# A change to a kernel

A Trainium2 kernel in Tile for eight cores. Each change is traced through the code before it is run; then its result is given, and at the end why.

## The inputs

From the reference program:

~~~python
kernel_name = 'mk_pixart_resid_d1_seqx_r8_8ba66b'
~~~

The reference program's inputs, by name, type and shape, before any split over the cores:

~~~text
x: bfloat16 [128, 64, 128]
cond_1024: bfloat16 [128, 128]
ctx_1024: bfloat16 [128, 64, 128]
L0_xcond_attn1_wq: bfloat16 [128, 1024]
L0_xcond_attn1_wk: bfloat16 [128, 1024]
L0_xcond_attn1_wv: bfloat16 [128, 1024]
L0_xcond_attn1_wo: bfloat16 [1024, 128]
L0_xcond_attn1_bo: bfloat16 [128]
L0_xcond_attn2_wq: bfloat16 [128, 1024]
L0_xcond_attn2_wk: bfloat16 [128, 1024]
L0_xcond_attn2_wv: bfloat16 [128, 1024]
L0_xcond_attn2_wo: bfloat16 [1024, 128]
L0_xcond_attn2_bo: bfloat16 [128]
L0_xcond_ff_w1: bfloat16 [128, 1024]
L0_xcond_ff_b1: bfloat16 [1024]
L0_xcond_ff_w2: bfloat16 [512, 128]
L0_xcond_ff_b2: bfloat16 [128]
L0_xcond_norm1_w: bfloat16 [128, 256]
L0_xcond_norm1_b: bfloat16 [256]
L0_xcond_norm2_w: bfloat16 [128, 256]
L0_xcond_norm2_b: bfloat16 [256]
L0_xcond_norm3_w: bfloat16 [128, 256]
L0_xcond_norm3_b: bfloat16 [256]
L0_ffn_wqkv: bfloat16 [24, 128]
L0_ffn_w1: bfloat16 [8, 704, 128]
L0_ffn_w2: bfloat16 [8, 128, 352]
~~~

## The kernel

This version passes the check below. Lines that stand in the diff are not repeated here, as marked.

~~~python
import numpy as np
import concourse.bass as bass
import concourse.tile as tile
from concourse import mybir
from concourse.kernels.custom_comms import mesh
dt = mybir.dt
A = mybir.AluOpType
AF = mybir.ActivationFunctionType
AX = mybir.AxisListType
F32, F32R, F16, BF16, U32 = dt.float32, dt.float32r, dt.float16, dt.bfloat16, dt.uint32
NG, NE, NF = 4, 8, 352
EPS = 1e-5
FO = (0, 128, 224)
def input_shard_spec():
    s = (("core_a", "core_b", "hbm"), None, None)
    return {"x": s, "ctx_1024": s, "cond_1024": s[:2]}
def kernel(tc, ins, outs):
    nc = tc.nc
    out = outs[0]
    W = {k[len("L0_xcond_"):]: v for k, v in ins.items() if k.startswith("L0_xcond_")}
    x, cond, ctx = ins["x"], ins["cond_1024"], ins["ctx_1024"]
    xf = x[:, :, :].rearrange("b s d -> (b s) d")
    cf = ctx[:, :, :].rearrange("b s d -> (b s) d")
    import contextlib
    st = contextlib.ExitStack()
    with st:
        cp = st.enter_context(tc.tile_pool(name="const", bufs=1))
        gp = st.enter_context(tc.tile_pool(name="grp", bufs=2))
        sp = st.enter_context(tc.tile_pool(name="small", bufs=3))
        pp = st.enter_context(tc.tile_pool(name="ps", bufs=8, space=bass.MemoryType.PSUM))
        def psum(name="ps", dtype=F32, n=512):
# ... lines 32 to 39 stand in the diff
        condT = const([128, 16], BF16, "condT")
        nc.scalar.dma_start_transpose(out=condT[:], in_=cond[:, :])
        def wload(name, eng, shape=None, ap=None):
            t = const(shape or [128, 1024], BF16, name)
            eng.dma_start(out=t[:], in_=ap if ap is not None else W[name][:, :])
            return t
        nw, nb, wts, rows = {}, {}, {}, {}
        def load_norm(i, eng):
            nw[i] = wload(f"norm{i}_w", eng, [128, 256])
            nb[i] = wload(f"norm{i}_b", eng, [128, 2], W[f"norm{i}_b"][:].rearrange("(h p) -> p h", p=128))
        def load_row(nm, eng):
            rows[nm] = const([128, 128], BF16, "r" + nm)
            eng.dma_start(out=rows[nm][:], in_=W[nm][:].partition_broadcast(128))
        load_norm(1, nc.scalar)
        wvr = gp.tile([128, 2, 1024], BF16, name="wvr", tag="P")
        def load_attn(i, what):
            for c in what:
                if c == "v":
                    nc.sync.dma_start(out=wvr[:, i - 1], in_=W[f"attn{i}_wv"][:, :])
                elif c == "o":
                    wts["o", i] = wload(f"attn{i}_wo", nc.sync, [128, 8, 128], W[f"attn{i}_wo"][:, :].rearrange("(hp p) d -> p hp d", p=128))
                else:
                    wts[c, i] = wload(f"attn{i}_w{c}", nc.sync)
        load_attn(1, "k")
        load_attn(1, "q")
        load_attn(1, "v")
        nc.scalar.dma_start(out=x0[:, 2:], in_=xr[:, 2:])
        load_row("attn1_bo", nc.sync)
        load_attn(1, "o")
        ctxT = const([128, 1024], BF16, "ctxT")
        KB = [const([128, 2, 8, 2, 64, 4], BF16, "KB0")]
        VB = [const([128, 2, 2, 4, 2, 64, 4], BF16, "VB0")]
        K2B = [KB[0][:, i].bitcast(F16) for i in range(2)]
        V2B = [VB[0][:, i].bitcast(F16) for i in range(2)]
        flat = lambda t: t[:].rearrange("p a b c k d -> p (a b c k d)").bitcast(F32)
# ... lines 75 to 85 stand in the diff
            for h in range(2):
                nc.tensor.matmul(ps[:, h * 16:h * 16 + 16], lhsT=nw[i][:, h * 128:h * 128 + 128], rhs=condT[:], start=True, stop=True)
            e = const([128, 2, 16], F32, f"emb{i}")
            b1 = const([128, 2], F32, f"embb{i}")
            nc.gpsimd.tensor_copy(b1[:], nb[i][:])
            nc.gpsimd.tensor_scalar(b1[:, 0:1], b1[:, 0:1], 1.0, None, A.add)
# ... lines 92 to 112 stand in the diff
            ps = psum("nT")
            for i, n in enumerate(tiles):
                nc.tensor.transpose(ps[:, i * 128:(i + 1) * 128], n[:], ident[:])
            return ps
        def adaln(g, which, ps):
            e = emb[which]
            sc = e[:, 0, g * 4:g * 4 + 4]
            sh = e[:, 1, g * 4:g * 4 + 4]
            v = lambda ap: ap.rearrange("p (b q) -> p b q", b=4)
            t1 = sp.tile([128, 256], F32, name="t1", tag="t1", bufs=2)
# ... lines 123 to 132 stand in the diff
        def two(ap):
            return ap.rearrange("p (c q) -> p c q", c=2)
        wvp = {}
        def permute_wv(i, eng):
            wvp[i] = const([128, 2, 2, 64, 4], BF16, f"wvp{i}")
            wr = wvr[:, i - 1].rearrange("d (b a h x) -> d h b x a", b=2, a=4, h=2)
            for h2 in range(2):
                for hb in range(2):
                    eng.tensor_copy(wvp[i][:, h2, hb], wr[:, h2, hb])
        def wv_half(i, h2):
            return wvp[i][:, h2].rearrange("d b x a -> d (b x a)")
        def kperm(ap):
            return ap.rearrange("p c k b -> p c b k")
        def stat(ap):
            return ap.rearrange("p s k -> p (s k)")
        def residual_bias(g, row, extra=None):
            r = sp.tile([128, 2, 128], F32, name="resb", tag="resb", bufs=3)
            for i in range(2):
                t = g * 2 + i
                nc.gpsimd.tensor_tensor(r[:, i, :], xl[:, t, :], rows[row][:], A.add)
                if extra is not None:
                    nc.gpsimd.tensor_tensor(r[:, i, :], r[:, i, :], extra[:, t, :], A.add)
            return r
        st8 = {}
        late = []
        def flush():
            while late:
# ... lines 160 to 270 stand in the diff
            b = slice(j * 64, j * 64 + 64)
            for hp in range(8):
                o = s[:, hp * 64:(hp + 1) * 64]
                if which == 1:
# ... lines 275 to 281 stand in the diff
            o = psum("o")
            for hp in range(8):
                rhs = P[:, j, hp * 64:(hp + 1) * 64]
                dst = o[:, hp * 64:(hp + 1) * 64]
                if which == 1:
                    for hl in range(2):
                        nc.tensor.matmul(dst, lhsT=stat(vb[:, hl, j % 2, j // 2 * 2 + hp // 4, :, :, hp % 4]), rhs=rhs, start=(hl == 0), stop=(hl == 1))
# ... lines 289 to 296 stand in the diff
            for j in range(4):
                s = score(which, g, j)
                nc.scalar.activation(e[:, j, :], s[:], AF.Exp, scale=0.125)
                if j:
                    zmm(j - 1)
                yield
            zmm(3)
            zs = sp.tile([8, 512], F32, name="zs", tag="zs", bufs=1)
# ... lines 305 to 314 stand in the diff
            OT = gp.tile([128, 2, 8, 256], BF16, name="OT", tag="OT")
            def norm(j):
                rb = psum("rb")
                nc.tensor.matmul(rb[:], lhsT=selb[:, j, :], rhs=r[:], start=True, stop=True)
                nc.vector.tensor_tensor(P[:, j, :], e[:, j, :].bitcast(F32), rb[:], A.mult)
            def value(j):
                o = pv(which, g, j, P)
                ov = o[:].rearrange("p (h q) -> p h q", h=8)
                split(OT[:, 0, :, j * 64:j * 64 + 64], OT[:, 1, :, j * 64:j * 64 + 64], ov)
            def proj(i):
                ps = psum("y")
                w = wts["o", which]
                for hp in range(8):
                    for hl in range(2):
                        nc.tensor.matmul(ps[:, :128], lhsT=OT[:, hl, hp, i * 128:(i + 1) * 128], rhs=w[:, hp, :],
                                         start=(hp == 0 and hl == 0), stop=(hp == 7 and hl == 1))
                nc.vector.tensor_tensor(xl[:, g * 2 + i, :], ps[:, :128], st8["res", which, g][:, i, :], A.add)
            norm(0)
            norm(1)
            yield
            value(0)
            norm(2)
            yield
            value(1)
            norm(3)
            yield
            value(2)
            proj(0)
            yield
            value(3)
            yield
            proj(1)
        def ffn(g):
            t0 = g * 2
            hT, res = st8["hT", 3, g], st8["res", 3, g]
            Fh = gp.tile([128, 2, 4, 256], BF16, name="Fh", tag="P")
            for c in range(4):
# ... lines 352 to 403 stand in the diff
            nc.vector.tensor_reduce(zz[:, :, :8], tn[:], AX.X, A.add)
            nc.vector.tensor_reduce(zz[:, :, 8:], dn[:], AX.X, A.add)
            nc.vector.reciprocal(zz[:, :, :8], zz[:, :, :8])
            lg = sp.tile([128, 2, 8], F32, name="lg", tag="lg", bufs=2)
            nc.vector.tensor_tensor(lg[:], zz[:, :, :8], zz[:, :, 8:], A.mult)
            m8 = sp.tile([128, 2, 8], F32, name="m8", tag="m8", bufs=2)
            i8 = sp.tile([128, 2, 8], U32, name="i8", tag="i8", bufs=2)
# ... lines 411 to 416 stand in the diff
            nc.gpsimd.tensor_tensor(sc[:, :, 0], m8[:, :, 0], m8[:, :, 1], A.subtract)
# ... lines 418 to 461 stand in the diff
        def send(g):
            a = allf[:, g]
            mesh.tile_mesh_allgather_device(tc, a, fin[:, 2 * g:2 * g + 2].rearrange("p t d -> p (t d)"), "R p f -> S p R f",
                                            replica_groups=[list(range(8))])
            for i in range(2):
                eng = nc.sync if i else nc.scalar
                eng.dma_start(out=of[:, :, 2 * g + i], in_=a[:, :, i * 128:(i + 1) * 128])
        def run(gen, n=10 ** 6):
# ... lines 470 to 569 stand in the diff
~~~

## The check

Each version is built for the chip and then run in the instruction-level simulator with its race detector on. The run must end, and the outputs must be finite and agree with the reference within bounds. A version can fail by a data race, a semaphore race, a deadlock, NaN or inf, wrong values, a read of memory that it has not written, or a refusal by the build. The simulator fills memory that was never written with NaN and refuses most reads of bytes that still belong to an earlier tile. Tile gives a tile its slot at its first write; tiles of one tag take their slots in the order in which the code first writes them, while other ready work may be reordered; a deadlock over slots is found when the kernel is built.

## Change 1, to the kernel above

~~~diff
--- before.py
+++ after.py
@@ -32,8 +32,6 @@
             return pp.tile([128, n], dtype, name=name, tag="ps")
         def const(shape, dtype, name):
             return cp.tile(shape, dtype, name=name)
-        def pe_sem():
-            pass
         x0 = const([128, 8, 128], BF16, "x0")
         xr = xf.rearrange("(t p) d -> p t d", p=128)
         nc.sync.dma_start(out=x0[:, :2], in_=xr[:, :2])
@@ -75,11 +73,12 @@
         flat7 = lambda t: t[:].rearrange("p a b c d k e -> p (a b c d k e)").bitcast(F32)
         mhalf = const([128, 4], F32, "mhalf")
         nc.gpsimd.memset(mhalf[:], -0.5)
-        io = sp.tile([128, 128], dt.int32, name="io", tag="nrm")
+        io = sp.tile([128, 128], dt.int32, name="io", tag="ic", bufs=1)
         nc.gpsimd.iota(io[:], pattern=[[1, 128]], base=0, channel_multiplier=-1)
         ident = const([128, 128], F32, "ident")
         nc.vector.tensor_scalar(ident[:], io[:], 0, None, A.is_equal)
-        nc.vector.memset(flat(KB[0]), 0.0)
+        nc.vector.memset(flat(KB[0])[:, :2048], 0.0)
+        nc.gpsimd.memset(flat(KB[0])[:, 2048:], 0.0)
         emb = {}
         def make_emb(i):
             ps = psum()
@@ -92,21 +91,22 @@
             for h in range(2):
                 nc.vector.tensor_scalar(e[:, h, :], ps[:, h * 16:h * 16 + 16], b1[:, h:h + 1], None, A.add)
             emb[i] = e
-        make_emb(1)
         xl = const([128, 8, 128], F32, "xl")
-        def ln_stats(src, n):
-            mv = sp.tile([128, 2, 2], F32, name="mv", tag="mv")
-            for i in range(n):
+        def ln_stats(src, tag="mv"):
+            mv = sp.tile([128, 2, 2], F32, name="mv", tag=tag)
+            for i in range(2):
                 s6 = sp.tile([128, 6], F32, name="s6", tag="s6")
                 nc.vector.bn_stats(s6[:], src(i))
                 nc.vector.bn_aggr(mv[:, i, :], s6[:])
+            return mv
+        def power(mv, mul, add, name):
             ve = sp.tile([128, 2], F32, name="ve", tag="ve")
-            nc.gpsimd.tensor_scalar(ve[:], mv[:, :, 1], EPS, None, A.add)
-            rs = sp.tile([128, 2], F32, name="rs", tag="rs")
+            nc.gpsimd.tensor_scalar(ve[:], mv[:, :, 1], mul, add, A.mult, A.add)
+            rs = sp.tile([128, 2], F32, name=name, tag=name)
             nc.gpsimd.tensor_tensor(rs[:], ve[:], mhalf[:, :2], A.pow)
-            return mv, rs
+            return rs
         def normed(i, src, mv, rs, name):
-            n = sp.tile([128, 128], F32, name=name, tag="nrm")
+            n = sp.tile([128, 128], F32, name=name, tag="nrm", bufs=4)
             nc.vector.tensor_scalar(n[:], src, mv[:, i, 0:1], rs[:, i:i + 1], A.subtract, A.mult)
             return n
         def transpose2(tiles):
@@ -123,10 +123,11 @@
             nc.vector.tensor_tensor(v(t1[:]), v(ps[:, :256]), sc[:, :, None].to_broadcast([128, 4, 64]), A.mult)
             t2 = sp.tile([128, 256], F32, name="t2", tag="t2", bufs=2)
             nc.gpsimd.tensor_tensor(v(t2[:]), v(t1[:]), sh[:, :, None].to_broadcast([128, 4, 64]), A.add)
-            hT = gp.tile([128, 2, 256], BF16, name="hT", tag="hT", bufs=3)
+            hT = gp.tile([128, 2, 256], BF16, name="hT", tag="hT", bufs=4)
+            st8["hT", which, g] = hT
+            yield
             nc.scalar.copy(hT[:, 0, :], t2[:])
             nc.gpsimd.tensor_tensor(hT[:, 1, :], t2[:], hT[:, 0, :], A.subtract)
-            return hT
         def split(dst_hi, dst_lo, ps):
             nc.scalar.copy(dst_hi, ps)
             nc.vector.tensor_tensor(dst_lo, ps, dst_hi, A.subtract)
@@ -160,111 +161,89 @@
                 late.pop()()
         def ln1(g):
             t0 = g * 2
-            mv, rs = ln_stats(lambda i: x0[:, t0 + i, :], 2)
-            v2 = sp.tile([128, 2], F32, name="v2", tag="v2")
-            nc.gpsimd.tensor_tensor(v2[:], rs[:], rs[:], A.mult)
-            nc.gpsimd.tensor_tensor(v2[:], v2[:], mv[:, :, 1], A.mult)
-            nc.gpsimd.tensor_scalar(v2[:], v2[:], EPS, None, A.add)
-            r2 = sp.tile([128, 2], F32, name="r2", tag="r2")
-            nc.gpsimd.tensor_tensor(r2[:], v2[:], mhalf[:, :2], A.pow)
-            nc.gpsimd.tensor_tensor(r2[:], r2[:], rs[:], A.mult)
+            mv = ln_stats(lambda i: x0[:, t0 + i, :])
+            r2 = power(mv, 1.0 + EPS, EPS * EPS, "r2")
+            yield
             ns = [normed(i, x0[:, t0 + i, :], mv, r2, "n1") for i in range(2)]
-            hT = adaln(g, 1, transpose2(ns))
+            yield
+            yield from adaln(g, 1, transpose2(ns))
+            yield
+            rs = power(mv, 1.0, EPS, "rs")
             for i in range(2):
                 nc.gpsimd.tensor_scalar(xl[:, t0 + i, :], x0[:, t0 + i, :], mv[:, i, 0:1], rs[:, i:i + 1], A.subtract, A.mult)
-            st8["hT", 1, g] = hT
             st8["res", 1, g] = residual_bias(g, "attn1_bo")
         def lnx(which, row, extra=None):
             def f(g):
                 t0 = g * 2
-                mv, rs = ln_stats(lambda i: xl[:, t0 + i, :], 2)
+                mv = ln_stats(lambda i: xl[:, t0 + i, :])
+                rs = power(mv, 1.0, EPS, "rs")
+                yield
                 ns = [normed(i, xl[:, t0 + i, :], mv, rs, "n2") for i in range(2)]
-                st8["hT", which, g] = adaln(g, which, transpose2(ns))
+                yield
+                yield from adaln(g, which, transpose2(ns))
+                yield
                 st8["res", which, g] = residual_bias(g, row, extra)
             return f
-        def pre1(g):
-            hT = st8["hT", 1, g]
-            Q = gp.tile([128, 2, 8, 256], BF16, name="Q", tag="Q")
-            Ks = gp.tile([128, 2, 8, 64, 4], BF16, name="Ks", tag="Ks", bufs=1)
-            Vs = gp.tile([128, 2, 2, 2, 2, 256], BF16, name="Vs", tag="Vs", bufs=1)
-            kb, vb = KB[0], VB[0]
-            st8["qkv", 1, g] = (Q, kb, vb)
-            for dst, w in ((Ks, wts["k", 1]), (Q, wts["q", 1])):
+        def kq(which, g):
+            one = which == 1
+            dt_ = BF16 if one else F16
+            n = 2 if one else 1
+            Q = gp.tile([128, n, 8, 256], dt_, name="Q", tag="Q")
+            Ks = gp.tile([128, n, 8, 64, 4], dt_, name="Ks", tag="Ks", bufs=1)
+            kb, vb = (KB[0], VB[0]) if one else (K2B[g % 2], V2B[g % 2])
+            st8["qkv", which, g] = (Q, kb, vb)
+            for dst, w in ((Ks, wts["k", which]), (Q, wts["q", which])):
+                if dst is Q or one:
+                    hT = st8["hT", which, g]
+                    rhs = [hT[:, 0, :], hT[:, 1, :]]
+                else:
+                    rhs = [ctxT[:, g * 256:g * 256 + 256]]
                 for c in range(4):
                     ps = psum("qk")
                     for k in range(2):
                         hp = 2 * c + k
-                        for hl in range(2):
-                            nc.tensor.matmul(ps[:, k * 256:(k + 1) * 256], lhsT=w[:, hp * 128:(hp + 1) * 128], rhs=hT[:, hl, :],
-                                             start=(hl == 0), stop=(hl == 1))
-                    hi, lo = (dst[:, hl, 2 * c:2 * c + 2] for hl in range(2))
+                        for r, x_ in enumerate(rhs):
+                            nc.tensor.matmul(ps[:, k * 256:(k + 1) * 256], lhsT=w[:, hp * 128:(hp + 1) * 128], rhs=x_,
+                                             start=(r == 0), stop=(r == len(rhs) - 1))
+                    parts = [dst[:, hl, 2 * c:2 * c + 2] for hl in range(n)]
+                    src = two(ps[:])
                     if dst is Ks:
-                        split(kperm(hi), kperm(lo), ps[:].rearrange("p (c b k) -> p c b k", c=2, b=4))
+                        parts = [kperm(p) for p in parts]
+                        src = ps[:].rearrange("p (c b k) -> p c b k", c=2, b=4)
+                    if one:
+                        split(*parts, src)
                     else:
-                        split(hi, lo, two(ps[:]))
+                        nc.scalar.copy(parts[0], src)
                     if dst is Ks and c == 3:
-                        for hl in range(2):
+                        for hl in range(n):
                             for h2 in range(2):
                                 pr = slice(h2 * 64, h2 * 64 + 64)
-                                nc.sync.dma_start(out=kb[pr, hl, :, h2], in_=Ks[pr, hl])
+                                nc.sync.dma_start(out=kb[pr, hl, :, h2] if one else kb[pr, :, h2], in_=Ks[pr, hl])
                     yield
+        def vv(which, g):
+            one = which == 1
+            n = 2 if one else 1
+            Vs = gp.tile([128, n, 2, 2, 2, 256], BF16 if one else F16, name="Vs", tag="Vs", bufs=1)
+            vb = st8["qkv", which, g][2]
             for h2 in range(2):
                 for i in range(2):
                     ps = psum("v")
-                    for hl in range(2):
-                        nc.tensor.matmul(ps[:], lhsT=hT[:, hl, i * 128:(i + 1) * 128], rhs=wv_half(1, h2), start=(hl == 0), stop=(hl == 1))
-                    split(Vs[:, 0, h2, i], Vs[:, 1, h2, i], two(ps[:]))
+                    for hl in range(n):
+                        l = st8["hT", 1, g][:, hl, i * 128:(i + 1) * 128] if one else ctxT[:, g * 256 + i * 128:g * 256 + i * 128 + 128]
+                        nc.tensor.matmul(ps[:], lhsT=l, rhs=wv_half(which, h2), start=(hl == 0), stop=(hl == n - 1))
+                    if one:
+                        split(Vs[:, 0, h2, i], Vs[:, 1, h2, i], two(ps[:]))
+                    else:
+                        nc.vector.tensor_copy(Vs[:, 0, h2, i], two(ps[:]))
                     yield
             def place():
                 for j in range(2):
                     for h2 in range(2):
-                        for hl in range(2):
-                            nc.sync.dma_start(out=vb[h2 * 64:h2 * 64 + 64, hl, j, :, h2].rearrange("p c x a -> p c (x a)"),
+                        for hl in range(n):
+                            dst = vb[h2 * 64:h2 * 64 + 64, hl, j, :, h2] if one else vb[h2 * 64:h2 * 64 + 64, j, :, h2]
+                            nc.sync.dma_start(out=dst.rearrange("p c x a -> p c (x a)"),
                                               in_=Vs[j * 64:j * 64 + 64, hl, h2].rearrange("p i c x -> p (i c) x"))
             late.append(place)
-        def pre2(g):
-            Ks = gp.tile([128, 8, 64, 4], F16, name="K2s", tag="Ks", bufs=1)
-            Vs = gp.tile([128, 2, 2, 2, 256], F16, name="V2s", tag="Vs", bufs=1)
-            Q = gp.tile([128, 8, 256], F16, name="Q2", tag="Q")
-            kb, vb = K2B[g % 2], V2B[g % 2]
-            st8["qkv", 2, g] = (Q, kb, vb)
-            gs = slice(g * 256, g * 256 + 256)
-            for c in range(4):
-                ps = psum("k2")
-                for k in range(2):
-                    hp = 2 * c + k
-                    nc.tensor.matmul(ps[:, k * 256:(k + 1) * 256], lhsT=wts["k", 2][:, hp * 128:(hp + 1) * 128], rhs=ctxT[:, gs], start=True, stop=True)
-                nc.scalar.copy(kperm(Ks[:, 2 * c:2 * c + 2]), ps[:].rearrange("p (c b k) -> p c b k", c=2, b=4))
-                if c == 3:
-                    for h2 in range(2):
-                        pr = slice(h2 * 64, h2 * 64 + 64)
-                        nc.sync.dma_start(out=kb[pr, :, h2], in_=Ks[pr])
-                yield
-            for h2 in range(2):
-                for i in range(2):
-                    ps = psum("v2")
-                    nc.tensor.matmul(ps[:], lhsT=ctxT[:, g * 256 + i * 128:g * 256 + i * 128 + 128], rhs=wv_half(2, h2), start=True, stop=True)
-                    nc.vector.tensor_copy(Vs[:, h2, i], two(ps[:]))
-                    yield
-            def place():
-                for j in range(2):
-                    for h2 in range(2):
-                        nc.sync.dma_start(out=vb[h2 * 64:h2 * 64 + 64, j, :, h2].rearrange("p c x a -> p c (x a)"),
-                                          in_=Vs[j * 64:j * 64 + 64, h2].rearrange("p i c x -> p (i c) x"))
-            if g == 0:
-                late.append(place)
-            else:
-                place()
-            hT = st8["hT", 2, g]
-            for c in range(4):
-                ps = psum("q2")
-                for k in range(2):
-                    hp = 2 * c + k
-                    for hl in range(2):
-                        nc.tensor.matmul(ps[:, k * 256:(k + 1) * 256], lhsT=wts["q", 2][:, hp * 128:(hp + 1) * 128], rhs=hT[:, hl, :],
-                                         start=(hl == 0), stop=(hl == 1))
-                nc.scalar.copy(Q[:, 2 * c:2 * c + 2, :], two(ps[:]))
-                yield
         def score(which, g, j):
             Q, kb, vb = st8["qkv", which, g]
             s = psum("s")
@@ -275,7 +254,7 @@
                     for n, (a, c) in enumerate(((0, 0), (0, 1), (1, 0))):
                         nc.tensor.matmul(o, lhsT=stat(kb[:, a, hp, :, :, j]), rhs=Q[:, c, hp, b], start=(n == 0), stop=(n == 2))
                 else:
-                    nc.tensor.matmul(o, lhsT=stat(kb[:, hp, :, :, j]), rhs=Q[:, hp, b], start=True, stop=True)
+                    nc.tensor.matmul(o, lhsT=stat(kb[:, hp, :, :, j]), rhs=Q[:, 0, hp, b], start=True, stop=True)
             return s
         def pv(which, g, j, P):
             Q, kb, vb = st8["qkv", which, g]
@@ -289,8 +268,9 @@
                 else:
                     nc.tensor.matmul(dst, lhsT=stat(vb[:, j % 2, j // 2 * 2 + hp // 4, :, :, hp % 4]), rhs=rhs, start=True, stop=True)
             return o
-        def main(which, g):
+        def scores(which, g, idx):
             e = gp.tile([128, 4, 512], F32R, name="e", tag="e")
+            st8["e", which, g] = e
             zps = psum("z")
             def zmm(j):
                 nc.tensor.matmul(zps[:], lhsT=selz[:, j, :], rhs=e[:, j, :], start=(j == 0), stop=(j == 3))
@@ -305,10 +285,14 @@
             nc.scalar.copy(zs[:], zps[:8, :])
             zr = sp.tile([128, 32], F32, name="zr", tag="zr", bufs=2)
             nc.sync.dma_start(out=zr[:], in_=zs[:].rearrange("r (c x) -> r c x", c=16))
+            st8["zr", which, g] = zr
+            yield
+        def values(which, g, idx):
+            e = st8["e", which, g]
             zi = sp.tile([128, 32], F32R, name="zi", tag="zi", bufs=2)
             with nc.allow_low_precision("rounded to the 12-bit matmul operand"):
-                nc.vector.reciprocal(zi[:], zr[:])
-            r = rz[g % 2]
+                nc.vector.reciprocal(zi[:], st8["zr", which, g][:])
+            r = rz[idx % 2]
             nc.sync.dma_start(out=r[:8, :].bitcast(F32).rearrange("r (c x) -> r c x", c=16), in_=zi[:].bitcast(F32))
             yield
             P = gp.tile([128, 4, 512], F16, name="P", tag="P")
@@ -352,52 +336,57 @@
                 ps = psum("u")
                 for k in (1, 0):
                     for hl in range(2):
-                        nc.tensor.matmul(ps[:, k * 256:(k + 1) * 256], lhsT=ffw1[:, (k * 4 + c) * 128:(k * 4 + c + 1) * 128], rhs=hT[:, hl, :],
+                        nc.tensor.matmul(ps[:, k * 256:(k + 1) * 256], lhsT=wts["ff1"][:, (k * 4 + c) * 128:(k * 4 + c + 1) * 128], rhs=hT[:, hl, :],
                                          start=(hl == 0), stop=(hl == 1))
                 gl = sp.tile([128, 256], F32, name="gl", tag="gl", bufs=2)
-                nc.scalar.activation(gl[:], ps[:, 256:], AF.Gelu, bias=fb[:, 4 + c:5 + c])
+                nc.scalar.activation(gl[:], ps[:, 256:], AF.Gelu, bias=wts["fb"][:, 4 + c:5 + c])
                 f32 = sp.tile([128, 256], F32, name="f32", tag="f32", bufs=2)
-                nc.vector.scalar_tensor_tensor(f32[:], ps[:, :256], fb[:, c:c + 1], gl[:], A.add, A.mult)
+                nc.vector.scalar_tensor_tensor(f32[:], ps[:, :256], wts["fb"][:, c:c + 1], gl[:], A.add, A.mult)
+                yield
                 nc.scalar.copy(Fh[:, 0, c, :], f32[:])
-                nc.gpsimd.tensor_tensor(Fh[:, 1, c, :], f32[:], Fh[:, 0, c, :], A.subtract)
-                yield
+                eng = nc.gpsimd if c % 2 else nc.vector
+                eng.tensor_tensor(Fh[:, 1, c, :], f32[:], Fh[:, 0, c, :], A.subtract)
+            yield
             for i in range(2):
                 ps = psum("y")
                 for c in range(4):
                     for hl in range(2):
-                        nc.tensor.matmul(ps[:, :128], lhsT=Fh[:, hl, c, i * 128:(i + 1) * 128], rhs=ffw2[:, c, :],
+                        nc.tensor.matmul(ps[:, :128], lhsT=Fh[:, hl, c, i * 128:(i + 1) * 128], rhs=wts["ff2"][:, c, :],
                                          start=(c == 0 and hl == 0), stop=(c == 3 and hl == 1))
                 nc.vector.tensor_tensor(xl[:, t0 + i, :], ps[:, :128], res[:, i, :], A.add)
-                yield
+            yield
         hN = const([128, 2, 1024], BF16, "hN")
-        sw = const([128, 8, 8], F32, "sw")
+        sw = const([128, 8, 8], F16, "sw")
         def gate(g):
             t0 = g * 2
-            mv, rs = ln_stats(lambda i: xl[:, t0 + i, :], 2)
+            mv = ln_stats(lambda i: xl[:, t0 + i, :])
+            rs = power(mv, 1.0, EPS, "rs")
+            yield
             ns = [normed(i, xl[:, t0 + i, :], mv, rs, "n4") for i in range(2)]
             gs = slice(g * 256, g * 256 + 256)
             ps = transpose2(ns)
             split(hN[:, 0, gs], hN[:, 1, gs], ps[:, :256])
+            yield
             mp = psum("m")
             for i in range(2):
                 for hl in range(2):
-                    nc.tensor.matmul(mp[:, i * 32:i * 32 + 32], lhsT=hN[:, hl, g * 256 + i * 128:g * 256 + i * 128 + 128], rhs=wg[:],
+                    nc.tensor.matmul(mp[:, i * 32:i * 32 + 32], lhsT=hN[:, hl, g * 256 + i * 128:g * 256 + i * 128 + 128], rhs=wts["wg"][:],
                                      start=(hl == 0), stop=(hl == 1))
-            yield
             m = sp.tile([128, 2, 32], F32, name="m", tag="m", bufs=2)
             nc.vector.tensor_copy(m[:], mp[:, :64].rearrange("p (i c) -> p i c", i=2))
             B4 = [128, 2, 8, 8]
             t4 = lambda nm: sp.tile(B4, F32, name=nm, tag="g" + nm, bufs=1)
             pr, tn, dn = t4("pr"), t4("tn"), t4("dn")
-            nc.gpsimd.tensor_tensor(pr[:], m[:, :, 0:8][:, :, :, None].to_broadcast(B4), m[:, :, 8:16][:, :, None, :].to_broadcast(B4), A.mult)
+            nc.vector.tensor_tensor(pr[:], m[:, :, 0:8][:, :, :, None].to_broadcast(B4), m[:, :, 8:16][:, :, None, :].to_broadcast(B4), A.mult)
             mx = sp.tile([128, 2, 8], F32, name="mx", tag="mx", bufs=2)
             nc.vector.tensor_reduce(mx[:], pr[:], AX.X, A.max)
-            nc.gpsimd.tensor_tensor(pr[:], pr[:], mx[:, :, :, None].to_broadcast(B4), A.subtract)
+            nc.vector.tensor_tensor(pr[:], pr[:], mx[:, :, :, None].to_broadcast(B4), A.subtract)
+            yield
             nc.scalar.activation(tn[:], pr[:], AF.Tanh, scale=0.5)
             nc.gpsimd.tensor_scalar(dn[:], tn[:], -1.0, 1.0, A.mult, A.add)
+            yield
             nc.vector.reciprocal(dn[:], dn[:])
-            nc.gpsimd.tensor_scalar(tn[:], tn[:], 1.0, None, A.add)
-            nc.gpsimd.tensor_tensor(tn[:], tn[:], dn[:], A.mult)
+            nc.vector.scalar_tensor_tensor(tn[:], tn[:], 1.0, dn[:], A.add, A.mult)
             nc.gpsimd.tensor_tensor(dn[:], tn[:], m[:, :, 24:32][:, :, None, :].to_broadcast(B4), A.mult)
             yield
             zz = sp.tile([128, 2, 16], F32, name="zz", tag="zz", bufs=2)
@@ -411,6 +400,7 @@
             for i in range(2):
                 nc.vector.max(m8[:, i], lg[:, i])
                 nc.vector.max_index(i8[:, i], m8[:, i], lg[:, i])
+            yield
             i8f = sp.tile([128, 2, 2], F32, name="i8f", tag="i8f", bufs=2)
             nc.gpsimd.tensor_copy(i8f[:], i8[:, :, :2])
             sc = sp.tile([128, 2, 2], F32, name="sc", tag="sc", bufs=2)
@@ -418,44 +408,54 @@
             nc.scalar.activation(sc[:, :, 1], sc[:, :, 0], AF.Tanh, scale=0.5)
             nc.gpsimd.tensor_scalar(sc[:, :, 0], sc[:, :, 1], 0.5, 0.5, A.mult, A.add)
             nc.gpsimd.tensor_scalar(sc[:, :, 1], sc[:, :, 1], -0.5, 0.5, A.mult, A.add)
+            yield
             s1 = sp.tile([128, 2, 2, 8], F32, name="s1", tag="s1", bufs=2)
             for i in range(2):
                 for k in range(2):
                     nc.vector.tensor_scalar(s1[:, i, k, :], icf[:, :8], i8f[:, i, k:k + 1], sc[:, i, k:k + 1], A.is_equal, A.mult)
-            nc.gpsimd.tensor_tensor(sw[:, t0:t0 + 2, :], s1[:, :, 0, :], s1[:, :, 1, :], A.add)
-            yield
+            nc.vector.tensor_tensor(sw[:, t0:t0 + 2, :], s1[:, :, 0, :], s1[:, :, 1, :], A.add)
+            yield
+            hs = gp.tile([128, 8, 256], BF16, name="hs", tag="P")
+            st8["hs", g] = hs
+            for e in range(0, NE, 2):
+                ps = psum("sb")
+                for k in range(2):
+                    for i in range(2):
+                        nc.tensor.matmul(ps[:, k * 256 + i * 128:k * 256 + i * 128 + 128],
+                                         lhsT=sw[:, t0 + i, e + k:e + k + 1].to_broadcast([128, 128]), rhs=identb[:], start=True, stop=True)
+                sb = sp.tile([128, 512], F16, name="sb", tag="sb", bufs=2)
+                nc.scalar.copy(sb[:], ps[:])
+                nc.gpsimd.tensor_tensor(hs[:, e:e + 2, :], two(sb[:]), hN[:, 0, gs][:, None, :].to_broadcast([128, 2, 256]), A.mult)
+                yield
         fin = const([128, 8, 128], BF16, "fin")
         def moe(g):
             gs = slice(g * 256, g * 256 + 256)
+            hs = st8["hs", g]
+            py = [psum("ye") for i in range(2)]
             def down(e, Hs):
-                py = psum("ye")
                 for i in range(2):
-                    t = g * 2 + i
                     for c in range(3):
-                        nc.tensor.matmul(py[:, i * 128:(i + 1) * 128], lhsT=Hs[:, c, i * 128:(i + 1) * 128], rhs=w2T[:, c, e * 128:(e + 1) * 128],
-                                         start=(c == 0), stop=(c == 2))
-                    dst = fin if e == NE - 1 else xl
-                    nc.vector.scalar_tensor_tensor(dst[:, t, :], py[:, i * 128:(i + 1) * 128], sw[:, t, e:e + 1], xl[:, t, :], A.mult, A.add)
+                        nc.tensor.matmul(py[i][:, :128], lhsT=Hs[:, c, i * 128:(i + 1) * 128], rhs=wts["w2"][:, c, e * 128:(e + 1) * 128],
+                                         start=(e == 0 and c == 0), stop=(e == NE - 1 and c == 2))
             prev = None
             for e in range(NE):
-                base = e * 704
-                Hs = gp.tile([128, 3, 256], BF16, name="Hs", tag="Hs")
-                for c0, cn in ((0, 2), (2, 1)):
-                    pa, pg = psum("a"), psum("g")
-                    for half, ps in ((0, pa), (1, pg)):
-                        for c in range(cn):
-                            o = base + half * 352 + FO[c0 + c]
-                            nc.tensor.matmul(ps[:, c * 256:(c + 1) * 256], lhsT=w1T[:, o:o + 128], rhs=hN[:, 0, gs], start=True, stop=True)
-                    sa = sp.tile([128, 512], BF16, name="sa", tag="sa")
-                    n = cn * 256
-                    nc.scalar.activation(sa[:, :n], pa[:, :n], AF.Silu)
-                    nc.vector.tensor_tensor(Hs[:, c0:c0 + cn, :], pg[:, :n].rearrange("p (c q) -> p c q", c=cn),
-                                            sa[:, :n].rearrange("p (c q) -> p c q", c=cn), A.mult)
+                Hs = gp.tile([128, 3, 256], BF16, name="Hs", tag="Hs", bufs=3)
+                for c in range(3):
+                    ps = psum("ag")
+                    for half, x_ in ((0, hN[:, 0, gs]), (1, hs[:, e, :])):
+                        o = e * 704 + half * 352 + FO[c]
+                        nc.tensor.matmul(ps[:, half * 256:(half + 1) * 256], lhsT=wts["w1"][:, o:o + 128], rhs=x_, start=True, stop=True)
+                    sa = sp.tile([128, 256], BF16, name="sa", tag="sa")
+                    nc.scalar.activation(sa[:], ps[:, :256], AF.Silu)
+                    nc.vector.tensor_tensor(Hs[:, c, :], ps[:, 256:], sa[:], A.mult)
                 if prev:
                     down(*prev)
                 prev = (e, Hs)
                 yield
             down(*prev)
+            for i in range(2):
+                t = g * 2 + i
+                nc.vector.tensor_tensor(fin[:, t, :], py[i][:, :128], xl[:, t, :], A.add)
             yield
         of = out[:, :, :].rearrange("b s d -> (b s) d").rearrange("(r t p) d -> p r t d", r=8, t=8, p=128)
         allf = KB[0][:].rearrange("p a b c k d -> p (a b c k d)").rearrange("p (g r f) -> p g r f", g=4, r=8)
@@ -470,100 +470,143 @@
             for _ in range(n):
                 if next(gen, "end") == "end":
                     return
-        ln1(0)
-        permute_wv(1, nc.gpsimd)
-        nc.gpsimd.memset(flat7(VB[0]), 0.0)
-        ip = const([128, 1], dt.int32, "ip")
-        nc.gpsimd.iota(ip[:], pattern=[[0, 1]], base=0, channel_multiplier=1)
-        ic = sp.tile([128, 128], dt.int32, name="ic", tag="nrm")
-        nc.gpsimd.iota(ic[:], pattern=[[1, 128]], base=0, channel_multiplier=0)
-        ipf = const([128, 1], F32, "ipf")
-        nc.vector.tensor_copy(ipf[:], ip[:])
-        icf = const([128, 128], F32, "icf")
-        nc.vector.tensor_copy(icf[:], ic[:])
-        ph = const([128, 1], F32, "ph")
-        nc.vector.tensor_scalar(ph[:], ipf[:], 64.0, None, A.is_ge)
-        ch = sp.tile([128, 128], F32, name="ch", tag="nrm")
-        nc.vector.tensor_scalar(ch[:], icf[:], 64.0, None, A.is_ge)
-        selz = const([128, 4, 128], F32R, "selz")
-        selb = const([128, 4, 128], F32R, "selb")
-        for j in range(4):
-            pj = const([128, 1], F32, f"pj{j}")
-            nc.vector.tensor_scalar(pj[:], ph[:], float(2 * j), None, A.add)
-            nc.vector.tensor_scalar(selz[:, j, :], icf[:], pj[:, 0:1], None, A.is_equal)
-            cj = sp.tile([128, 128], F32, name=f"cj{j}", tag="cj", bufs=1)
-            nc.vector.tensor_scalar(cj[:], ch[:], float(2 * j), None, A.add)
-            nc.vector.tensor_scalar(selb[:, j, :], cj[:], ipf[:, 0:1], None, A.is_equal)
-        rz = []
-        for i in range(2):
-            t = const([128, 512], F32R, f"rz{i}")
-            nc.vector.tensor_scalar(t[:].rearrange("p (a b) -> p a b", a=4), icf[:, None, :].to_broadcast([128, 4, 128]), 0.0, None, A.mult)
-            rz.append(t)
-        run(pre1(0))
-        flush()
-        ln1(1)
-        def loads2():
-            nc.sync.dma_start_transpose(out=ctxT[:], in_=cf)
-            load_norm(2, nc.sync)
-            load_row("attn2_bo", nc.sync)
-            for c in "kvqo":
-                load_attn(2, c)
-            make_emb(2)
-            permute_wv(2, nc.gpsimd)
-        def loads3():
-            load_norm(3, nc.sync)
-            load_row("ff_b2", nc.sync)
-            make_emb(3)
-        loads2()
-        jobs = [(main, 1, g) for g in range(4)] + [(main, 2, g) for g in range(4)]
-        lns = [ln1] * 4 + [lnx(2, "attn2_bo")] * 4 + [lnx(3, "ff_b2", x0)] * 4
-        for i, (fn, which, g) in enumerate(jobs):
-            if i == 1:
-                loads3()
-                ffw1 = wload("ff_w1", nc.sync)
+        ET = mybir.EngineType
+        with tc.manual_schedule(engines={ET.Pool, ET.DVE, ET.SP}):
+            l0, l1 = ln1(0), ln1(1)
+            run(l0, 1)
+            make_emb(1)
+            run(l0, 3)
+            run(l1, 1)
+            run(l0, 1)
+            permute_wv(1, nc.gpsimd)
+            k0 = kq(1, 0)
+            run(k0, 2)
+            run(l1, 1)
+            run(k0, 2)
+            run(l1, 1)
+            run(k0, 1)
+            run(l1, 2)
+            run(k0)
+            nc.gpsimd.memset(flat7(VB[0]), 0.0)
+            ip = const([128, 1], dt.int32, "ip")
+            nc.gpsimd.iota(ip[:], pattern=[[0, 1]], base=0, channel_multiplier=1)
+            ic = sp.tile([128, 128], dt.int32, name="ic", tag="ic", bufs=1)
+            nc.gpsimd.iota(ic[:], pattern=[[1, 128]], base=0, channel_multiplier=0)
+            ipf = const([128, 1], F32, "ipf")
+            nc.gpsimd.tensor_copy(ipf[:], ip[:])
+            icf = const([128, 128], F32, "icf")
+            nc.gpsimd.tensor_copy(icf[:], ic[:])
+            ph = const([128, 1], F32, "ph")
+            nc.vector.tensor_scalar(ph[:], ipf[:], 64.0, None, A.is_ge)
+            ch = sp.tile([128, 128], F32, name="ch", tag="ch", bufs=1)
+            nc.vector.tensor_scalar(ch[:], icf[:], 64.0, None, A.is_ge)
+            selz = const([128, 4, 128], F32R, "selz")
+            selb = const([128, 4, 128], F32R, "selb")
+            for j in range(4):
+                pj = const([128, 1], F32, f"pj{j}")
+                nc.vector.tensor_scalar(pj[:], ph[:], float(2 * j), None, A.add)
+                nc.vector.tensor_scalar(selz[:, j, :], icf[:], pj[:, 0:1], None, A.is_equal)
+                cj = sp.tile([128, 128], F32, name=f"cj{j}", tag="cj", bufs=1)
+                nc.vector.tensor_scalar(cj[:], ch[:], float(2 * j), None, A.add)
+                nc.vector.tensor_scalar(selb[:, j, :], cj[:], ipf[:, 0:1], None, A.is_equal)
+            identb = const([128, 128], F16, "identb")
+            nc.gpsimd.tensor_copy(identb[:], ident[:])
+            rz = []
+            for i in range(2):
+                t = const([128, 512], F32R, f"rz{i}")
+                nc.vector.tensor_scalar(t[:].rearrange("p (a b) -> p a b", a=4), icf[:, None, :].to_broadcast([128, 4, 128]), 0.0, None, A.mult)
+                rz.append(t)
+        def loads(i):
+            if i == 0:
+                nc.sync.dma_start_transpose(out=ctxT[:], in_=cf)
+                load_norm(2, nc.sync)
+                load_row("attn2_bo", nc.sync)
+                for c in "kvqo":
+                    load_attn(2, c)
+                make_emb(2)
+                permute_wv(2, nc.gpsimd)
+            elif i == 1:
+                load_norm(3, nc.sync)
+                load_row("ff_b2", nc.sync)
+                make_emb(3)
+                wts["ff1"] = wload("ff_w1", nc.sync)
                 ffb1 = wload("ff_b1", nc.sync, [128, 8], W["ff_b1"][:].rearrange("(c p) -> p c", p=128))
-                ffw2 = wload("ff_w2", nc.sync, [128, 4, 128], W["ff_w2"][:, :].rearrange("(c p) d -> p c d", p=128))
-                fb = const([128, 8], F32, "fb")
-                nc.gpsimd.tensor_copy(fb[:], ffb1[:])
-            if i == 2:
-                wg = const([128, 32], BF16, "wg")
+                wts["ff2"] = wload("ff_w2", nc.sync, [128, 4, 128], W["ff_w2"][:, :].rearrange("(c p) d -> p c d", p=128))
+                wts["fb"] = const([128, 8], F32, "fb")
+                nc.gpsimd.tensor_copy(wts["fb"][:], ffb1[:])
+            elif i == 2:
+                wg = wts["wg"] = const([128, 32], BF16, "wg")
                 for r in (0, 8):
                     nc.sync.dma_start_transpose(out=wg[:, 2 * r:2 * r + 16], in_=ins["L0_ffn_wqkv"][r:r + 16, :])
-                w1T = const([128, NE * 704], BF16, "w1T")
+                w1T = wts["w1"] = const([128, NE * 704], BF16, "w1T")
                 w1f = ins["L0_ffn_w1"][:, :, :].rearrange("e f d -> (e f) d")
                 for q in range(4):
                     nc.sync.dma_start_transpose(out=w1T[:, q * 1408:(q + 1) * 1408], in_=w1f[q * 1408:(q + 1) * 1408, :])
-                w2T = const([128, 3, NE * 128], BF16, "w2T")
+            elif i == 3:
+                w2T = wts["w2"] = const([128, 3, NE * 128], BF16, "w2T")
                 w2f = ins["L0_ffn_w2"][:, :, :].rearrange("e d f -> (e d) f")
                 for c in range(3):
                     nc.sync.dma_start_transpose(out=w2T[:, c, :], in_=w2f[:, FO[c]:FO[c] + 128])
                 nc.gpsimd.memset(w2T[:32, 2, :], 0.0)
-            m = fn(which, g)
-            nxt = i + 1
-            p = pre1(nxt) if nxt < 4 else pre2(nxt - 4) if nxt < 8 else iter(())
-            run(m, 5)
-            run(p, 7)
-            if i + 2 < 12:
-                lns[i + 2]((i + 2) % 4)
+        jobs = [(1, g) for g in range(4)] + [(2, g) for g in range(4)]
+        lns = [ln1] * 4 + [lnx(2, "attn2_bo")] * 4 + [lnx(3, "ff_b2", x0)] * 4
+        nil = lambda: iter(())
+        old = nil()
+        for i in range(9):
+            S = scores(*jobs[i], i) if i < 8 else nil()
+            V = vv(*jobs[i]) if i < 8 else nil()
+            K = kq(*jobs[i + 1]) if i < 7 else nil()
+            L = lns[i + 2]((i + 2) % 4) if i + 2 < 12 else nil()
+            if i:
+                run(old, 1)
+            run(S, 1)
+            run(L, 1)
+            run(K, 1)
+            run(S, 1)
+            run(K, 1)
+            run(S, 1)
+            run(L, 1)
+            run(K, 1)
+            run(S, 2)
+            run(K, 1)
+            run(old, 1)
+            run(V, 1)
+            run(L, 1)
             for _ in range(5):
-                run(m, 1)
-                run(p, 1)
-            run(m)
-            run(p)
+                run(old, 1)
+                run(K, 1)
+                run(V, 1)
+                run(L, 1)
+            run(old)
+            run(K)
+            run(V)
+            run(L)
             flush()
+            loads(i)
+            if i < 8:
+                old = values(*jobs[i], i)
         gates = [gate(g) for g in range(4)]
+        L = lns[11](3)
+        F = [ffn(g) for g in range(4)]
+        run(F[0], 5)
+        run(L, 2)
         for g in range(4):
-            f = ffn(g)
-            run(f, 4)
-            if g < 2:
-                lns[8 + g + 2](g + 2)
-            run(f)
-            if g:
-                run(gates[g - 1])
-        mo = moe(0)
-        run(mo, 1)
-        run(gates[3])
+            nx = F[g + 1] if g < 3 else nil()
+            run(nx, 2)
+            run(F[g])
+            run(L, 2)
+            G = gates[g]
+            for _ in range(3):
+                run(G, 1)
+                run(nx, 1)
+            if g < 3:
+                run(G)
+        mo = None
         for g in range(4):
+            mo = moe(g)
+            if g == 0:
+                for _ in range(8):
+                    run(mo, 1)
+                    run(gates[3], 2)
             run(mo)
             send(g)
-            mo = moe(g + 1) if g < 3 else None
~~~

### Trace

1. Hunks in order.
- `pe_sem` is removed.
- `io` moves to tag `ic`, bufs 1; the memset of `KB[0]` is split at fp32 column 2048.
- `ln_stats` loses its power step; `power(mv, mul, add, name)` is new; `normed` has bufs 4.
- `adaln` becomes a generator; `hT` has 4 slots and yields before its write.
- `ln1`/`lnx` become generators. `pre1`/`pre2` become `kq` and `vv`; `Ks` and `Vs` have one slot each.
- `score` indexes `Q[:, 0, hp, b]`. `main` becomes `scores` and `values`.
- `ffn` yields between `f32` and the `Fh` writes; its weights come from `wts`.
- `gate` gains yields, a float16 `sw`, and a new tile `hs` under tag `P`, built from PSUM tiles `sb`. `moe` keeps two `py` banks and reads `hs`.
- The prologue sits in `tc.manual_schedule`; `loads(i)`, a software-pipelined loop of 9 trips and a new tail follow.

2. Is the new power equal to the old pair? Before: v2 = v/(v+EPS)+EPS, times 1/(v+EPS) under the root, so r2 = (v + EPS(v+EPS))^-0.5. Now: `power(mv, 1.0 + EPS, EPS * EPS, "r2")` gives (v(1+EPS)+EPS²)^-0.5. These are the same.

3. Memset split: `KB[0]` has 2·8·2·64·4 = 8192 bf16 = 4096 fp32 columns. Vector takes 0..2047 and GpSimd 2048..4095, so every zero block that the block-diagonal layout needs is still written.

4. Prologue. `ln1` stops after `r2`, after `normed`, inside `adaln`, and after `adaln`. `run(l0, 1)`, `make_emb(1)`, `run(l0, 3)` therefore write `emb[1]` before `adaln` reads it and fill `hT(1,0)` before `kq(1, 0)` starts. `l1` takes 1+1+1+2 = 5 steps and finishes. `nrm` holds 4 tiles in 4 slots. Tag `ic` with one slot carries `io`, last read by `ident`, then the new `ic`. In-order engines meet no reader placed behind a writer here.

5. Does trip i overwrite K too early? K makes 3 steps before `run(S, 2)`, which covers score j=3. The fourth K step, c == 3, holds the DMA into `kb`, so it is traced after all four score reads. `place` runs at `flush()`, after `run(old)` has traced every read of the previous V. The last loop trip, i=8, has only `old` and L. Names hold too: `vv` reads `st8["qkv", which, g][2]`, set by `kq` one trip earlier, and `wts["k", 2]` is loaded by `loads(0)` ahead of trip 3.

6. Slots in the loop. `e` has 2: e(i) starts after the readers of e(i-2), which ran in trip i-1. `hT` has 4: i, i+1 and i+2 are alive, three tiles. `resb` has 3, but res(i-1), res(i), res(i+1) are alive when res(i+2) is written in pass 2 of the inner loop, and `proj(1)` of i-1 comes in pass 5. Is that a cycle? `proj` needs `OT`, `wts["o", …]`, a PSUM bank and res(i-1), none of which depends on res(i+2). Outside the manual block ready work can pass the blocked write, so this only delays.

7. The tail, tag `P`. Pool `grp` has bufs=2, and neither `Fh = gp.tile(..., tag="P")` nor `hs = gp.tile([128, 8, 256], BF16, name="hs", tag="P")` overrides that. Its tenants are `wvr`, `P`, `Fh` and now `hs`. `wvr` ends at `permute_wv(2)` and the last `P` in trip 8, so both slots are free or soon free at `run(F[0], 5)`. `ffn` yields after each c (4), after the `Fh` writes (5), and after y (6).

8. By hand, first writes on tag `P`:
- `run(F[0], 5)`: Fh0 is filled.
- g=0: `run(nx, 2)` writes Fh1 (c=0). `run(F[0])` reads Fh0 for y and frees it. Three steps finish Fh1. `run(G)` on `gates[0]` writes hs0. Slots: Fh1, hs0.
- g=1: `run(nx, 2)` wants Fh2. y of F[1] is traced just after and does not depend on Fh2, so Fh1 frees and Fh2 gets its slot. `run(G)` then writes hs1.
- g=2: hs1 waits on Fh2, freed by y of F[2]. That y needs only Fh2, finished by step 5 of F[2], so it proceeds. Slots: hs0, hs1.
- Fh3, traced by `run(nx, 2)` at g=2, comes next on the tag after hs1.

9. Who frees hs0? Its only readers are the matmuls in `moe(0)`, `x_` = `hs[:, e, :]` for e = 0..7. `mo = moe(g)` is created and run only after the whole g loop. hs1 is read only by `moe(1)`, still later. So Fh3 waits for `moe(0)` to finish.

10. Can `moe(0)` be moved ahead of Fh3? It would need PSUM tiles `py` and `ag`, all from the one tag `ps` of 8 banks, whose tiles are first written in code order. Between Fh3 and `moe(0)` that order holds the y tiles of `F[3]`: `ps = psum("y")`, whose first matmul has `lhsT=Fh[:, hl, c, …]`, i.e. Fh3. That matmul cannot be issued before Fh3 is written, so no later `ps` tile can be first written either.

11. The cycle: Fh3 write → slot of hs0 → `moe(0)` matmuls → `ps` tiles behind y of F[3] → Fh3 read → Fh3 write. Does any other route exist? A PSUM tile freed early does not help, because the block is order and missing data, not bank count. The transpose in `gates[3]` also depends on `xl` of g=3, written behind that same y, and is traced before `moe(0)` too. hs0, hs1 and hs2 are all traced before the first `moe` read, with two slots.

12. Remaining places. `f32` has 2 slots: with Fh3 blocked, c=0 and c=1 of F[3] hold both, so c=2 and c=3 keep their PSUM tiles, which tightens the same knot. In `moe`, the `py` tiles accumulate over 24 matmuls each in their own bank, with `start` only at e=0, c=0. The Trainium skill's page on PSUM says a first matmul clears the bits of its whole bank, and nothing else writes those two banks, so the sums stand. Scaling the gate half by `sw` before the up projection is linear, so the product matches weighting at the end. `sw` as a stationary operand with a zero step and float16 is paired with a float16 `identb`; a stationary operand from SBUF is allowed. The `hs` multiply on GpSimd reads SBUF only (`sb`, `hN`). PSUM is 2 KiB per bank; `ag` uses 512 fp32 columns, one bank.

13. `hs` (8·256·2 = 4096 bytes) equals the existing size of tag `P`, so that tag does not grow. The full SBUF sum is not formed here. `tc.manual_schedule` is not described in what is printed; the names passed look ordinary.

14. Weighing: arithmetic, K/V ordering and PSUM accumulation hold. The slot cycle on tag `P`, closed by the order of tag `ps`, depends on no timing and is met on every schedule. The forecast is that the build stops with a deadlock over the slots of tag `P`, before any simulation.

Verdict before the run: it deadlocks (chance of passing: 4 in 100).

### Result

The version deadlocked.

~~~text
concourse.bass_interp.DeadlockException: Deadlock detected!
Tile Fh_3171 (needed by I-3181, InstTensorCopy from kernel.py::346) is waiting for a slot of tag 'P' of pool 'grp' (bufs=2); all of that tag's slots are held by hs_2971, hs_3138.
Tile f32_3232 (needed by I-3233, InstTensorScalarPtr from kernel.py::344) is waiting for a slot of tag 'f32' (without tag= or offset=, a tile's tag is its name) of pool 'small' (bufs=2); all of that tag's slots are held by f32_3179, f32_3190.
Tile sb_3322 (needed by I-3323, InstTensorCopy from kernel.py::427) is waiting for a slot of tag 'sb' (without tag= or offset=, a tile's tag is its name) of pool 'small' (bufs=2); all of that tag's slots are held by sb_3306, sb_3314.
If the tiles on a line above must be live at the same time, raise bufs= for their tag or give some of them another tag.
Core 0, ins I-3182, InstTensorTensor from kernel.py::348 deadlocked waiting for instruction I-3181, InstTensorCopy from kernel.py::346 to complete in instruction I-3182
Core 0, ins I-3224, InstTensorTensor from kernel.py::348 deadlocked waiting for instruction I-3223, InstTensorCopy from kernel.py::346 to complete in instruction I-3224
Core 0, ins I-3243, InstTensorCopy from kernel.py::346 deadlocked waiting for instruction I-3233, InstTensorScalarPtr from kernel.py::344 to complete in instruction I-3243
Core 0, ins I-3244, InstTensorTensor from kernel.py::348 deadlocked waiting for instruction I-3233, InstTensorScalarPtr from kernel.py::344 to complete in instruction I-3244
Core 0, ins I-3253, InstTensorScalarPtr from kernel.py::344 deadlocked waiting for instruction I-3233, InstTensorScalarPtr from kernel.py::344 to start in instruction I-3253
Core 0, ins I-3268, InstTensorCopy from kernel.py::346 deadlocked waiting for instruction I-3253, InstTensorScalarPtr from kernel.py::344 to complete in instruction I-3268
[cut]
~~~

## Trying a fix

Steps 8 to 11 found it: `Fh_3171` is Fh3, `hs_2971` and `hs_3138` are hs0 and hs1; the `f32` and `sb` lines follow. All four `hs` need slots outside `P`: the idle two-slot tags `Q` and `OT` supply them without more space.

~~~diff
--- before.py
+++ after.py
@@ -416,5 +416,5 @@
             nc.vector.tensor_tensor(sw[:, t0:t0 + 2, :], s1[:, :, 0, :], s1[:, :, 1, :], A.add)
             yield
-            hs = gp.tile([128, 8, 256], BF16, name="hs", tag="P")
+            hs = gp.tile([128, 8, 256], BF16, name="hs", tag=("Q", "OT")[g % 2])
             st8["hs", g] = hs
             for e in range(0, NE, 2):
~~~

hs0 and hs2 take the two `Q` slots, hs1 and hs3 the two `OT` slots, all last read in the loop, so no `hs` waits for `moe`. `Fh` alternates on `P`, each freed by its y matmuls. At 4096 bytes `hs` fits the 8192-byte slots and adds no space. What remains is risk the deadlock hid: a race, the broadcast float16 `sw` operand, or rounding of `hs`. Chance of passing: 77 in 100.

The patched version passed the check.

The run confirms that the slot cycle is gone and that the rest of change 1 passes the check; it was not run on a chip. The patch cures the fault and takes back no part of the change. One claim is too wide: "All four `hs` need slots outside `P`". The message shows Fh3 blocked by hs0 and hs1 alone. hs2 is first written by `run(G)` at g=2, and hs3 after three steps of `moe(0)`, both behind every `Fh`. By the code, with hs0 and hs1 moved, these two could stay on `P`, in the slots that the y matmuls of `F[2]` and `F[3]` free. That version was not run.

## Why change 1 failed

The rule that decides is the stated Tile rule that tiles of one tag are first written in code order. It holds for `ps` as well as for `P`, so the reader that would free a slot can itself queue behind the tile that waits for it.

Before the change `P` carried only `wvr`, the attention `P` and `Fh`. Each `Fh` was read by its own y matmuls inside the same `ffn(g)`, and no tile on the tag had to outlive the loop over g.

On a chip. The build stops while the instructions are being ordered, so no program exists and nothing reaches a chip.

The trace in hindsight. Steps 8 to 11 decided it: the hand run of first writes, the search for the last reader, and the second tag that closes the cycle. Recounted, `l1` takes 1+1+1+2 = 5 steps, and each `py` bank takes 8·3 = 24 matmuls. Step 7 is loose in one place: the first four yields of `ffn` stand inside each c, between `f32` and that c's `Fh` writes, as step 1 says; the counts of step 8 hold. Step 12 foresaw the `f32` knot that the message prints, though not the wait on `sb_3322`. The patched version keeps the rest of the change unaltered and passes, which settles for the check the doubts about the K/V order, the `resb` slots, the zero-step `sw` operand and `tc.manual_schedule`, whose description step 13 left open.

To carry over. When a change gives a new long-lived tile an existing tag, list that tag's first writes in code order and find the last reader of each holder. If that reader is traced after the next first write, check whether it also waits, through another tag such as `ps`, through data or through the order of an engine, for work that needs the blocked tile.
